# A change to a kernel

A Trainium2 kernel in raw Bass. Each change is traced through the code before it is run; then its result is given, and at the end why.

## The inputs

From the reference program:

~~~python
kernel_name = 'mk_gnn_ffn_d1_gnn_r8_f16b9f'
~~~

The reference program's inputs, by name, type and shape:

~~~text
x: float32 [6250, 256]
src: int32 [100000]
dst: int32 [100000]
edge_weight1: float32 [100000, 1]
L0_gnn_W_src: float32 [256, 256]
L0_gnn_W_dst: float32 [256, 256]
L0_gnn_att_src: float32 [4, 64]
L0_gnn_att_dst: float32 [4, 64]
L0_gnn_bias: float32 [256]
L0_gnn_ln_gamma: float32 [256]
L0_gnn_ln_beta: float32 [256]
L0_gnn_prelu_w: float32 [256]
L0_ffn_Wg: float32 [256, 8]
L0_ffn_bg: float32 [8]
L0_ffn_bias: float32 [8]
L0_ffn_W1: float32 [8, 256, 512]
L0_ffn_b1: float32 [8, 512]
L0_ffn_W2: float32 [8, 512, 256]
L0_ffn_b2: float32 [8, 256]
~~~

## The kernel

This version passes the check below. Parts that the changes do not touch are left out, as marked.

~~~python
import numpy as np
import concourse.bass as bass
from concourse import mybir
from contextlib import ExitStack
F32 = mybir.dt.float32
F32R = mybir.dt.float32r
I32 = mybir.dt.int32
I16 = mybir.dt.int16
BF16 = mybir.dt.bfloat16
ALU = mybir.AluOpType
ACT = mybir.ActivationFunctionType
AX = mybir.AxisListType
P = 128
N, D = 6250, 256
E = 100000
HEADS, HC = 4, 64
NEG_SLOPE, LN_EPS = 0.2, 1e-5
TILES = -(-N // P)
NP_ = TILES * P
PAD_NODE = NP_ - 1
CH = 7
CHUNKS = TILES // CH
ET = 8
SUP = ET * P
NSUP = -(-E // SUP)
EP = NSUP * SUP
ROW = D + HEADS
KD = D // P
NX, HID = 8, 512
KH = HID // P
GT = 4
GROUPS = TILES // GT
PARTS = 3
SLOTS = 4
TINY = 1e-30
assert TILES % CH == 0 and NSUP % SLOTS == 2 and TILES - GROUPS * GT == 1
def hold(engine, semaphore, value, passed):
    engine.wait_ge(semaphore, value)
    engine.sem_inc(passed, 1)
def build_program(nc, x, src_idx, dst_part, dst_row, W_src, W_dst, att_src, att_dst, bias, ln_gamma, ln_beta,
# ... lines 41 to 43 left out
    table = nc.dram_tensor("h_src_table", [NP_, ROW], F32).ap()
    table_tiles = table.rearrange("(t p) c -> p t c", p=P)
    bounds_dram = nc.dram_tensor("bounds_dram", [NSUP, 2], I32).ap()
    dst16 = nc.dram_tensor("dst16", [NSUP, SUP], I16).ap()
    x1_dram = nc.dram_tensor("x1_dram", [NP_, D], F32).ap()
    x1_tiles = x1_dram.rearrange("(t p) d -> p t d", p=P)
    whole = ExitStack()
    with whole:
        def sb(name, shape, dt=F32, ctx=whole):
            return ctx.enter_context(nc.sbuf_tensor(name, shape, dt))
        def ps(name, shape, ctx):
            return ctx.enter_context(nc.psum_tensor(name, shape, F32))
        def sem(name):
            return whole.enter_context(nc.semaphore(name))
# ... lines 58 to 61 left out
        sp_passed, dve_passed, pe_passed, pool_passed = sem("sp_passed"), sem("dve_passed"), sem("pe_passed"), sem("pool_passed")
        acc_ctx = ExitStack()
        with acc_ctx:
            acc = sb("acc", [P, TILES + 1, ROW], F32, acc_ctx)
            edge_ctx = ExitStack()
            node_id = sb("node_id", [P, TILES], F32, edge_ctx)
            col_id = sb("col_id", [P, P], F32, edge_ctx)
            node_parts = sb("node_parts", [P, TILES, PARTS * 2 * HEADS], BF16, edge_ctx)
            block_base = sb("block_base", [P, TILES], F32, edge_ctx)
            dst_f = sb("dst_f", [P, NSUP * ET], F32, edge_ctx)
            with ExitStack() as c:
# ... lines 73 to 93 left out
                lohi = sb("lohi", [NSUP, 2], F32, c)
                lohi_i = sb("lohi_i", [NSUP, 2], I32, c)
                node_id_i = sb("node_id_i", [P, TILES], I32, c)
                col_id_i = sb("col_id_i", [P, P], I32, c)
                ps_T = ps("ps_T", [P, 2, 512], c)
                ps_h = ps("ps_h", [P, 2, 512], c)
                dst_in, rows16_ready, dst16_out = sem("dst_in"), sem("rows16_ready"), sem("dst16_out")
                x_in, w_in, rows_in, table_out = sem("x_in"), sem("w_in"), sem("rows_in"), sem("table_out")
# ... lines 102 to 108 left out
                def _(sp):
                    sp.dma_start(rows[:], dst_row).then_inc(rows_in, 16)
                    sp.dma_start(dst_i[:], dst_part).then_inc(dst_in, 16)
                    with sp.Fori(0, CHUNKS) as g:
                        sp.dma_start(xs[:, bass.ds(g * CH, CH), :], x_tiles[:, bass.ds(g * CH, CH), :]).then_inc(x_in, 16)
                        hold(sp, x_in, g * 16 + 16, sp_passed)
                    sp.wait_ge(rows16_ready, 1)
                    sp.dma_start(dst16, rows16[:]).then_inc(dst16_out, 16)
                    sp.wait_ge(dst16_out, 16)
                    hold(sp, lohi_ready, 1, sp_passed)
                    sp.dma_start(bounds_dram, lohi_i[:]).then_inc(bounds_in, 16)
                    hold(sp, bounds_in, 16, sp_passed)
                    sp.dma_start(bounds[:], bounds_dram[None, :, :]).then_inc(bounds_in, 16)
                    hold(sp, bounds_in, 32, sp_passed)
                    with sp.Fori(0, CHUNKS) as g:
                        hold(sp, h_out, g * CH + CH + 1, sp_passed)
                        sp.dma_start(table_tiles[:, bass.ds(g * CH, CH), :], hs[:, bass.ds(g * CH, CH), :]).then_inc(table_out, 16)
                    hold(sp, table_out, 16 * CHUNKS, sp_passed)
                @block.scalar
                def _(act):
                    act.dma_start(w_aug[:, :, 0:D], W_src.rearrange("(k p) n -> p k n", p=P)).then_inc(w_in, 16)
                    act.dma_start(w_dst[:], W_dst.rearrange("(k p) n -> p k n", p=P)).then_inc(w_in, 16)
                    act.dma_start(att_b[:, 0, :], att_src.partition_broadcast(P)).then_inc(w_in, 16)
                    act.dma_start(att_b[:, 1, :], att_dst.partition_broadcast(P)).then_inc(w_in, 16)
                    act.wait_ge(consts, 1)
                    with act.Fori(0, CHUNKS) as g:
                        act.wait_ge(stats_ready, g + 1)
                        nc.scalar.activation(sd[:], meanvar[:, :, 1], ACT.Sqrt,
                                             bias=eps[:]).then_inc(sd_ready, 1)
                    with act.Fori(0, CHUNKS) as g:
                        act.wait_ge(rstd_ready, g + 1)
                        for j in range(CH):
                            t = g * CH + j
                            act.wait_ge(xT_done, t + 1)
                            nc.scalar.activation(xn[:, j, :], xs[:, bass.ds(t, 1), :], ACT.Identity,
                                                 bias=nmr[:, bass.ds(t, 1)], scale=rstd[:, bass.ds(t, 1)]).then_inc(xn_ready, 1)
                            act.wait_ge(xT_done, t + CH + 1)
                            act.wait_ge(h_done, t + 1)
                            nc.scalar.copy(xnT[:, j, :, :], ps_T[:, j % 2, 0:D]).then_inc(xT_ready, 1)
                @block.gpsimd
                def _(pool):
                    nc.gpsimd.memset(ident[:], 0.0)
                    nc.gpsimd.memset(eps[:], LN_EPS)
                    nc.gpsimd.iota(node_id_i[:], pattern=[[P, TILES]], base=0, channel_multiplier=1)
                    nc.gpsimd.iota(col_id_i[:], pattern=[[1, P]], base=0, channel_multiplier=0)
                    pool.drain()
                    nc.gpsimd.tensor_copy(node_id[:], node_id_i[:])
                    nc.gpsimd.tensor_copy(col_id[:], col_id_i[:])
                    nc.gpsimd.affine_select(out=ident[:], in_=ident[:], compare_op=ALU.not_equal, fill=1.0, base=0,
                                            pattern=[[-1, P]], channel_multiplier=1)
                    pool.drain()
                    nc.gpsimd.memset(gmax_all[:], 0.0).then_inc(consts, 1)
                    nc.gpsimd.memset(acc[:], 0.0)
                    pool.wait_ge(consts, 1)
                    pool.wait_ge(gmax_ready, 1)
                    nc.gpsimd.partition_all_reduce(gmax_all[:], gmax[:], P, bass.bass_isa.ReduceOp.max).then_inc(gmax_done, 1)
                @block.vector
                def _(dve):
                    dve.sem_inc(h_out, 1)
                    dve.wait_ge(w_in, 64)
                    for side, w in ((0, w_aug[:, :, 0:D]), (1, w_dst[:])):
                        nc.vector.tensor_tensor(prod[:], w, att_b[:, side, :].unsqueeze(1).to_broadcast([P, KD, D]), ALU.mult)
                        dve.drain()
                        lo = D + side * HEADS
                        nc.vector.tensor_reduce(w_aug[:, :, lo:lo + HEADS], prod[:].rearrange("p k (h c) -> p k h c", h=HEADS),
                                                AX.X, ALU.add)
                        dve.drain()
                    nc.vector.memset(gmax[:], 0.0).then_inc(w_ready, 1)
# ... lines 177 to 183 left out
                    dve.drain()
                    nc.vector.tensor_scalar(lohi_i[:, 1:2], lohi_i[:, 1:2], 1, None, ALU.add).then_inc(lohi_ready, 1)
                    nc.vector.tensor_copy(rows16[:], rows[:]).then_inc(rows16_ready, 1)
                    dve.wait_ge(dst_in, 16)
                    nc.vector.tensor_copy(dst_f[:], dst_i[:])
                    dve.wait_ge(consts, 1)
                    nc.vector.tensor_scalar(block_base[:], node_id[:], node_id[:, 0:1], None, ALU.subtract)
                    with dve.Fori(0, CHUNKS) as g:
                        dve.wait_ge(x_in, g * 16 + 16)
                        for j in range(CH):
# ... lines 194 to 201 left out
                        nc.vector.scalar_tensor_tensor(out=nmr[:, bass.ds(g * CH, CH)], in0=meanvar[:, :, 0],
                                                       scalar=-1.0, in1=rstd[:, bass.ds(g * CH, CH)], op0=ALU.mult,
                                                       op1=ALU.mult).then_inc(rstd_ready, 1)
                    with dve.Fori(0, CHUNKS) as g:
                        for j in range(CH):
                            t = g * CH + j
                            dve.wait_ge(h_done, t + CH + 1)
                            nc.vector.tensor_copy(hs[:, bass.ds(t, 1), :], ps_h[:, j % 2, 0:ROW])
                            nc.vector.tensor_copy(node_tab[:, bass.ds(t, 1), 0:HEADS],
                                                  ps_h[:, j % 2, ROW:ROW + HEADS]).then_inc(h_out, 1)
                    dve.drain()
                    nc.vector.tensor_reduce(gmax[:], hs[:, :, D:ROW].rearrange("p t h -> p h t"), AX.X, ALU.max).then_inc(gmax_ready, 1)
                    dve.wait_ge(gmax_done, 1)
                    nc.vector.tensor_tensor(shift_z[:], node_tab[:, :, 0:HEADS],
                                            gmax_all[:].unsqueeze(1).to_broadcast([P, TILES, HEADS]), ALU.add)
                    dve.drain()
                    nc.vector.scalar_tensor_tensor(out=node_tab[:, :, HEADS:2 * HEADS], in0=shift_z[:], scalar=NEG_SLOPE,
# ... lines 219 to 227 left out
                    nc.vector.tensor_tensor(part[2], left[:], part[1], ALU.subtract)
                @block.tensor
                def _(pe):
                    pe.sem_inc(xT_done, CH)
                    pe.sem_inc(h_done, CH)
                    pe.wait_ge(consts, 1)
                    pe.wait_ge(w_ready, 1)
                    with pe.Fori(0, CHUNKS) as g:
                        for j in range(CH):
                            t = g * CH + j
                            pe.wait_ge(xn_ready, t + 1)
                            for k in range(KD):
                                i = nc.tensor.transpose(ps_T[:, j % 2, k * P:(k + 1) * P], xn[:, j, k * P:(k + 1) * P], ident[:])
                            i.then_inc(xT_done, 1)
                            pe.wait_ge(xT_ready, t + 1)
                            pe.wait_ge(h_out, t + 1 if j == 0 else t)
                            for k in range(KD):
                                i = nc.tensor.matmul(ps_h[:, j % 2, 0:D + 2 * HEADS], xnT[:, j, k, :], w_aug[:, k, :],
                                                     start=(k == 0), stop=(k == KD - 1))
                            i.then_inc(h_done, 1)
            with edge_ctx:
                with ExitStack() as c:
                    msg = sb("msg", [P, SLOTS, ET, ROW], F32, c)
                    idx = sb("idx", [P, SLOTS, ET], I32, c)
                    row_b = sb("row_b", [P, 2, SUP], I16, c)
                    sel_n = sb("sel_n", [P, 2, SUP // 2], BF16, c)
                    sel_e = sb("sel_e", [P, 2, ET // 2, P], F32, c)
                    edge_tab = sb("edge_tab", [P, ET, 2 * HEADS], F32, c)
                    score = sb("score", [P, 2, ET, HEADS], F32, c)
                    zeros = sb("zeros", [1, PARTS * ET * 2 * HEADS], BF16, c)
                    ps_tab = ps("ps_tab", [P, 2, 512], c)
                    ps_agg = ps("ps_agg", [P, 512], c)
                    idx_in = [sem(f"idx_in{u}") for u in range(SLOTS)]
                    gathered = [sem(f"gathered{u}") for u in range(SLOTS)]
                    row_in = [sem(f"row_in{u}") for u in range(2)]
                    row_used, zeros_ready = sem("row_used"), sem("zeros_ready")
                    seln_ready = [sem(f"seln_ready{h}") for h in range(2)]
                    seln_used = [sem(f"seln_used{h}") for h in range(2)]
                    tab_done, tab_out = sem("tab_done"), sem("tab_out")
                    score_ready, p_ready, msg_ready, msg_used = sem("score_ready"), sem("p_ready"), sem("msg_ready"), sem("msg_used")
                    sele_ready = [sem(f"sele_ready{h}") for h in range(2)]
                    sele_used = [sem(f"sele_used{h}") for h in range(2)]
                    added = sem("added")
                    block = c.enter_context(nc.Block())
                    HALF = ET // 2
                    TURNS = (NSUP - 2) // SLOTS
                    def steps(engine, step):
                        with engine.Fori(0, TURNS) as i:
                            for u in range(SLOTS):
                                step(i * SLOTS + u, u, i, True)
                        for u in range(2):
                            step(TURNS * SLOTS + u, u, TURNS, u == 0)
                    def load_bounds(engine, regs, s):
                        engine.load(regs, bounds[0:1, bass.ds(s, 1), :] if not isinstance(s, int) else bounds[0:1, s, :])
                    def block_range(engine, regs):
                        return engine.snap(regs[0], min_val=0, max_val=TILES - 1), engine.snap(regs[1], min_val=1, max_val=TILES)
                    @block.sync
                    def _(sp):
                        for u in range(SLOTS):
                            sp.dma_start(idx[:, u, :], src_idx[u]).then_inc(idx_in[u], 16)
                        for u in range(2):
                            sp.dma_start(row_b[:, u, :], dst16[u:u + 1, :].partition_broadcast(P)).then_inc(row_in[u], 16)
                        with sp.Fori(0, (NSUP - SLOTS - 2) // SLOTS) as i:
                            for u in range(SLOTS):
                                s = i * SLOTS + u
                                hold(sp, row_used, s + 1, sp_passed)
                                sp.dma_start(row_b[:, u % 2, :], dst16[bass.ds(s + 2, 1), :].partition_broadcast(P)).then_inc(row_in[u % 2], 16)
                                hold(sp, gathered[u], i * (16 * ET) + 16 * ET, sp_passed)
                                sp.dma_start(idx[:, u, :], src_idx[bass.ds(s + SLOTS, 1)].rearrange("a p r -> (a p) r")).then_inc(idx_in[u], 16)
                        for s in range(NSUP - SLOTS - 2, NSUP - 2):
                            sp.wait_ge(row_used, s + 1)
                            sp.dma_start(row_b[:, s % 2, :], dst16[s + 2:s + 3, :].partition_broadcast(P)).then_inc(row_in[s % 2], 16)
                            if s + SLOTS < NSUP:
                                sp.wait_ge(gathered[s % SLOTS], (s // SLOTS + 1) * 16 * ET)
                                sp.dma_start(idx[:, s % SLOTS, :], src_idx[s + SLOTS]).then_inc(idx_in[s % SLOTS], 16)
                    @block.gpsimd
                    def _(pool):
                        def step(s, u, i, more):
                            pool.wait_ge(idx_in[u], i * 16 + 16)
                            hold(pool, msg_used, s + 1, pool_passed)
                            for r in range(ET):
                                nc.gpsimd.indirect_dma_start(
                                    out=msg[:, u, r, :], out_offset=None, in_=table,
                                    in_offset=bass.IndirectOffsetOnAxis(ap=idx[:, u, r:r + 1], axis=0)
                                ).then_inc(gathered[u], 16)
                        steps(pool, step)
                    @block.scalar
                    def _(act):
                        def weigh(s, u):
                            act.wait_ge(score_ready, s + 1)
                            nc.scalar.activation(msg[:, u, :, D:ROW], score[:, u % 2, :, :], ACT.Exp).then_inc(p_ready, 1)
                        def step(s, u, i, more):
                            if more:
                                weigh(s + 1, (u + 1) % SLOTS)
                        weigh(0, 0)
                        steps(act, step)
                    @block.vector
                    def _(dve):
                        nc.vector.memset(zeros[:], 0.0)
                        nc.vector.memset(ps_agg[:], 0.0)
                        dve.drain().then_inc(zeros_ready, 1)
                        npair, epair, b_prev = (dve.alloc_register(n) for n in ("npair", "epair", "b_prev"))
                        now, nxt = ([dve.alloc_register(f"{n}{k}") for k in range(2)] for n in ("now", "next"))
                        dve.reg_mov(npair, 1)
                        dve.reg_mov(epair, 1)
                        dve.reg_mov(b_prev, TILES)
                        def select_nodes(s, u, i, regs):
                            lo, end = block_range(dve, regs)
                            hold(dve, row_in[u % 2], (s // 2 if isinstance(s, int) else i * (SLOTS // 2) + u // 2) * 16 + 16, dve_passed)
                            with dve.Fori(lo, end) as b:
                                n = dve.snap(npair)
                                for h in range(2):
                                    dve.wait_ge(seln_used[h], n)
                                    nc.vector.tensor_scalar(sel_n[:, h, :], row_b[:, u % 2, h * (SUP // 2):(h + 1) * (SUP // 2)],
                                                            node_id[:, bass.ds(b, 1)], None, ALU.is_equal).then_inc(seln_ready[h], 1)
                                dve.reg_add(npair, npair, 1)
                            dve.drain().then_inc(row_used, 1)
                        def scores(s, u, i):
                            sc = score[:, u % 2, :, :]
                            dve.wait_ge(tab_done, s + 1)
                            nc.vector.tensor_reduce(edge_tab[:], ps_tab[:, u % 2, 0:PARTS * ET * 2 * HEADS].rearrange(
                                "p (r k c) -> p r c k", r=ET, k=PARTS), AX.X, ALU.add).then_inc(tab_out, 1)
                            dve.drain()
                            dve.wait_ge(gathered[u], i * (16 * ET) + 16 * ET)
                            nc.vector.tensor_tensor(sc, msg[:, u, :, D:ROW], edge_tab[:, :, 0:HEADS], ALU.add)
                            dve.drain()
                            nc.vector.scalar_tensor_tensor(out=sc, in0=sc, scalar=NEG_SLOPE, in1=sc, op0=ALU.mult, op1=ALU.max)
                            dve.drain()
                            nc.vector.tensor_tensor(sc, sc, edge_tab[:, :, HEADS:2 * HEADS], ALU.subtract).then_inc(score_ready, 1)
                        def add_last():
                            b = dve.snap(b_prev, min_val=0, max_val=TILES)
                            nc.vector.tensor_tensor(acc[:, bass.ds(b, 1), :], acc[:, bass.ds(b, 1), :],
                                                    ps_agg[:, 0:ROW].unsqueeze(1), ALU.add).then_inc(added, 1)
                        def step(s, u, i, more):
                            nu, ni = (u + 1) % SLOTS, i + (u + 1) // SLOTS
                            if more:
                                load_bounds(dve, nxt, s + 1)
                                select_nodes(s + 1, nu, ni, nxt)
                            dve.wait_ge(p_ready, s + 1)
                            h4 = msg[:, u, :, 0:D].rearrange("p r (h c) -> p r h c", h=HEADS)
                            nc.vector.tensor_tensor(h4, h4, msg[:, u, :, D:ROW].unsqueeze(3).to_broadcast([P, ET, HEADS, HC]),
                                                    ALU.mult).then_inc(msg_ready, 1)
                            if more:
                                scores(s + 1, nu, ni)
                            lo, end = block_range(dve, now)
                            with dve.Fori(lo, end) as b:
                                n = dve.snap(epair)
                                for h in range(2):
                                    dve.wait_ge(sele_used[h], n)
                                    if h == 1:
                                        add_last()
                                    dst = dst_f[:, bass.ds(s * ET + h * HALF, HALF)]
                                    nc.vector.scalar_tensor_tensor(
                                        out=sel_e[:, h, :, :], in0=col_id[:].unsqueeze(1).to_broadcast([P, HALF, P]),
                                        scalar=block_base[:, bass.ds(b, 1)], in1=dst.unsqueeze(2).to_broadcast([P, HALF, P]),
                                        op0=ALU.add, op1=ALU.is_equal).then_inc(sele_ready[h], 1)
                                dve.reg_add(epair, epair, 1)
                                dve.reg_mov(b_prev, b)
                            if more:
                                for k in range(2):
                                    dve.reg_mov(now[k], nxt[k])
                        load_bounds(dve, now, 0)
                        select_nodes(0, 0, 0, now)
                        scores(0, 0, 0)
                        steps(dve, step)
                        n = dve.snap(epair)
                        dve.wait_ge(sele_used[1], n)
                        add_last()
                    @block.tensor
                    def _(pe):
                        for h in range(2):
                            pe.sem_inc(seln_used[h], 1)
                            pe.sem_inc(sele_used[h], 1)
                        pe.sem_inc(msg_used, SLOTS)
                        pe.sem_inc(tab_out, 2)
                        pe.wait_ge(zeros_ready, 1)
                        npair, epair = pe.alloc_register("npair"), pe.alloc_register("epair")
                        now, nxt = ([pe.alloc_register(f"{n}{k}") for k in range(2)] for n in ("now", "next"))
                        pe.reg_mov(npair, 1)
                        pe.reg_mov(epair, 1)
                        W = PARTS * 2 * HEADS
                        def tables(s, u, regs):
                            lo, end = block_range(pe, regs)
                            pe.wait_ge(tab_out, s + 1)
                            bank = ps_tab[:, u % 2, 0:ET * W]
                            nc.tensor.matmul(bank, zeros[:, 0:P], zeros[:], start=True, stop=False)
                            with pe.Fori(lo, end) as b:
                                n = pe.snap(npair)
                                for h in range(2):
                                    pe.wait_ge(seln_ready[h], n)
                                    for r in range(HALF):
                                        at = (h * HALF + r) * W
                                        m = nc.tensor.matmul(bank[:, at:at + W], sel_n[:, h, r * P:(r + 1) * P],
                                                             node_parts[:, bass.ds(b, 1), :], start=False, stop=False)
                                    m.then_inc(seln_used[h], 1)
                                pe.reg_add(npair, npair, 1)
                            nc.tensor.matmul(bank, zeros[:, 0:P], zeros[:], start=False, stop=True).then_inc(tab_done, 1)
                        def step(s, u, i, more):
                            if more:
                                load_bounds(pe, nxt, s + 1)
                                tables(s + 1, (u + 1) % SLOTS, nxt)
                            hold(pe, msg_ready, s + 1, pe_passed)
                            lo, end = block_range(pe, now)
                            with pe.Fori(lo, end) as b:
                                n = pe.snap(epair)
                                for h in range(2):
                                    pe.wait_ge(sele_ready[h], n)
                                    if h == 0:
                                        pe.wait_ge(added, n)
                                    for r in range(HALF):
                                        m = nc.tensor.matmul(ps_agg[:, 0:ROW], sel_e[:, h, r, :], msg[:, u, h * HALF + r, :],
                                                             start=(h + r == 0), stop=(h * HALF + r == ET - 1))
                                    m.then_inc(sele_used[h], 1)
                                pe.reg_add(epair, epair, 1)
                            pe.drain().then_inc(msg_used, 1)
                            if more:
                                for k in range(2):
                                    pe.reg_mov(now[k], nxt[k])
                        load_bounds(pe, now, 0)
                        tables(0, 0, now)
                        steps(pe, step)
                with ExitStack() as c:
                    xr = sb("xr", [P, CH, D], F32, c)
                    o = sb("o", [P, CH, D], F32, c)
                    pos = sb("pos", [P, CH, D], F32, c)
                    x1 = sb("x1", [P, CH, D], F32, c)
                    rden = sb("rden", [P, TILES, HEADS], F32, c)
                    vec = sb("vec", [P, 4, D], F32, c)
                    stats = sb("stats4", [P, CH, 6], F32, c)
                    meanvar = sb("meanvar4", [P, CH, 2], F32, c)
                    sd = sb("sd4", [P, CH], F32, c)
                    rstd = sb("rstd4", [P, CH], F32, c)
                    nmr = sb("nmr4", [P, CH], F32, c)
                    vec_in, xr_in, x1_stored = sem("vec_in"), sem("xr_in"), sem("x1_stored")
                    stats_ready, sd_ready, rstd_ready = sem("stats4_ready"), sem("sd4_ready"), sem("rstd4_ready")
                    norm_ready, y_ready, pos_ready, x1_ready, x_added = sem("norm4_ready"), sem("y4_ready"), sem("pos4_ready"), sem("x1_ready"), sem("x4_added")
                    block = c.enter_context(nc.Block())
                    def row(k):
                        return vec[:, k, :].unsqueeze(1).to_broadcast([P, CH, D])
                    @block.sync
                    def _(sp):
                        for k, v in enumerate((bias, ln_gamma, ln_beta, prelu_w)):
                            sp.dma_start(vec[:, k, :], v.partition_broadcast(P)).then_inc(vec_in, 16)
                        with sp.Fori(0, CHUNKS) as g:
                            hold(sp, x1_ready, g + 1, sp_passed)
                            sp.dma_start(xr[:], x_tiles[:, bass.ds(g * CH, CH), :]).then_inc(xr_in, 16)
                            hold(sp, x1_ready, g + 2, sp_passed)
                            sp.dma_start(x1_tiles[:, bass.ds(g * CH, CH), :], x1[:]).then_inc(x1_stored, 16)
                            hold(sp, x1_stored, 16 * g + 32, sp_passed)
                    @block.gpsimd
                    def _(pool):
                        with pool.Fori(0, CHUNKS) as g:
                            pool.wait_ge(xr_in, 16 * g + 16)
                            pool.wait_ge(pos_ready, g + 1)
                            nc.gpsimd.tensor_tensor(xr[:], xr[:], pos[:], ALU.add).then_inc(x_added, 1)
                    @block.scalar
                    def _(act):
                        with act.Fori(0, CHUNKS) as g:
                            act.wait_ge(stats_ready, g + 1)
                            nc.scalar.activation(sd[:], meanvar[:, :, 1], ACT.Sqrt, bias=eps[:]).then_inc(sd_ready, 1)
                            act.wait_ge(rstd_ready, g + 1)
                            for j in range(CH):
                                i = nc.scalar.activation(o[:, j, :], o[:, j, :], ACT.Identity, bias=nmr[:, j:j + 1], scale=rstd[:, j:j + 1])
                            i.then_inc(norm_ready, 1)
                            act.wait_ge(y_ready, g + 1)
                            nc.scalar.activation(pos[:], o[:], ACT.Relu).then_inc(pos_ready, 1)
                    @block.vector
                    def _(dve):
                        dve.sem_inc(x1_ready, 1)
                        dve.sem_inc(x1_stored, 16)
                        nc.vector.tensor_scalar(rden[:], acc[:, 0:TILES, D:ROW], TINY, None, ALU.max)
                        dve.drain()
                        nc.vector.reciprocal(rden[:], rden[:])
                        dve.drain()
                        dve.wait_ge(vec_in, 64)
                        with dve.Fori(0, CHUNKS) as g:
                            dve.drain()
                            nc.vector.tensor_tensor(o[:].rearrange("p t (h c) -> p t h c", h=HEADS),
                                                    acc[:, bass.ds(g * CH, CH), 0:D].rearrange("p t (h c) -> p t h c", h=HEADS),
                                                    rden[:, bass.ds(g * CH, CH), :].unsqueeze(3).to_broadcast([P, CH, HEADS, HC]), ALU.mult)
                            dve.drain()
                            nc.vector.tensor_tensor(o[:], o[:], row(0), ALU.add)
                            dve.drain()
                            for j in range(CH):
                                nc.vector.bn_stats(stats[:, j, :], o[:, j, :])
                            dve.drain()
                            for j in range(CH):
                                i = nc.vector.bn_aggr(meanvar[:, j, :], stats[:, j, :])
                            i.then_inc(stats_ready, 1)
                            dve.wait_ge(sd_ready, g + 1)
                            nc.vector.reciprocal(rstd[:], sd[:])
                            dve.drain()
                            nc.vector.scalar_tensor_tensor(out=nmr[:], in0=meanvar[:, :, 0], scalar=-1.0, in1=rstd[:],
                                                           op0=ALU.mult, op1=ALU.mult).then_inc(rstd_ready, 1)
                            dve.wait_ge(norm_ready, g + 1)
                            nc.vector.tensor_tensor(o[:], o[:], row(1), ALU.mult)
                            dve.drain()
                            nc.vector.tensor_tensor(o[:], o[:], row(2), ALU.add).then_inc(y_ready, 1)
                            dve.wait_ge(pos_ready, g + 1)
                            nc.vector.scalar_tensor_tensor(out=o[:], in0=o[:], scalar=0.0, in1=row(3), op0=ALU.min, op1=ALU.mult)
                            dve.drain()
                            dve.wait_ge(x_added, g + 1)
                            dve.wait_ge(x1_stored, 16 * g + 16)
                            nc.vector.tensor_tensor(x1[:], xr[:], o[:], ALU.add).then_inc(x1_ready, 1)
        with ExitStack() as c:
            w1h = sb("w1h", [P, NX, KD, HID], F32R, c)
# ... lines 534 to 566 left out
            combT = sb("combT", [NX, GT, P], F32, c)
            ps_h = ps("ps_h5", [P, KH, 512], c)
            ps_y = ps("ps_y5", [P, GT, 512], c)
            small_in, raw_in, raw_used = sem("small_in"), [sem("raw_in0"), sem("raw_in1")], sem("raw_used")
            ramp_ready, b1T_done, b1T_ready, weights_ready = sem("ramp_ready"), sem("b1T_done"), sem("b1T_ready"), sem("weights_ready")
# ... lines 572 to 579 left out
            HU = NX * KH
            block = c.enter_context(nc.Block())
            def groups(engine, body):
                with engine.Fori(0, GROUPS) as g:
                    body(g, g * GT, GT, (g % 2) * GT, g * (NX * GT))
                body(GROUPS, GROUPS * GT, 1, (GROUPS % 2) * GT, GROUPS * NX * GT)
            @block.sync
            def _(sp):
                sp.dma_start(wg[:], Wg.rearrange("(k p) n -> p k n", p=P)).then_inc(small_in, 16)
                sp.dma_start(gate_b[:, 0, :], bg.partition_broadcast(P)).then_inc(small_in, 16)
                sp.dma_start(gate_b[:, 1, :], gbias.partition_broadcast(P)).then_inc(small_in, 16)
                sp.dma_start(b1_rows[:], b1.rearrange("e (k p) -> (e k) p", p=P)).then_inc(small_in, 16)
                sp.dma_start(b2_sb[:], b2).then_inc(small_in, 16)
                for g in range(2):
                    sp.dma_start(y[:, g * GT:(g + 1) * GT, :], x1_tiles[:, g * GT:(g + 1) * GT, :]).then_inc(x1_in, 16)
                    hold(sp, x1_in, 16 * g + 16, sp_passed)
                with sp.Fori(0, NX) as e:
                    hold(sp, raw_used, 2 * e + 1, sp_passed)
                    sp.dma_start(raw[:, 0, :].rearrange("p (k n) -> p k n", k=KD),
                                 W1[bass.ds(e, 1)].rearrange("a (k p) n -> p (a k) n", p=P)).then_inc(raw_in[0], 16)
                    hold(sp, raw_used, 2 * e + 2, sp_passed)
                    sp.dma_start(raw[:, 1, :].rearrange("p (k n) -> p k n", k=KH),
                                 W2[bass.ds(e, 1)].rearrange("a (k p) n -> p (a k) n", p=P)).then_inc(raw_in[1], 16)
                def store(g, slot, tile, tiles):
                    sp.dma_start(out_tiles[:, bass.ds(tile, tiles), :] if not isinstance(tile, int) else out_tiles[:, tile:tile + tiles, :],
                                 y[:, bass.ds(slot, tiles), :] if not isinstance(slot, int) else y[:, slot:slot + tiles, :]
                                 ).then_inc(y_out, 16)
                    hold(sp, y_out, 16 * g + 16, sp_passed)
                with sp.Fori(0, GROUPS - 2) as g:
                    hold(sp, y_added, g * (NX * GT) + NX * GT, sp_passed)
                    store(g, (g % 2) * GT, g * GT, GT)
                    sp.dma_start(y[:, bass.ds((g % 2) * GT, GT), :], x1_tiles[:, bass.ds(g * GT + 2 * GT, GT), :]).then_inc(x1_in, 16)
                for g in (GROUPS - 2, GROUPS - 1):
                    hold(sp, y_added, (g + 1) * NX * GT, sp_passed)
                    store(g, (g % 2) * GT, g * GT, GT)
                    if g == GROUPS - 2:
                        slot = (GROUPS % 2) * GT
                        sp.dma_start(y[:, slot:slot + 1, :], x1_tiles[:, GROUPS * GT:TILES, :]).then_inc(x1_in, 16)
                hold(sp, y_added, GROUPS * NX * GT + NX, sp_passed)
                store(GROUPS, (GROUPS % 2) * GT, GROUPS * GT, 1)
            @block.gpsimd
            def _(pool):
                nc.gpsimd.iota(ramp_i[:], pattern=[[0, GT], [1, NX]], base=-NX, channel_multiplier=0)
                pool.drain()
                nc.gpsimd.tensor_copy(ramp[:], ramp_i[:]).then_inc(ramp_ready, 1)
            @block.scalar
            def _(act):
                act.wait_ge(b1T_done, 1)
                nc.scalar.copy(b1T[:], ps_y[:, 0, 0:NX * KH]).then_inc(b1T_ready, 1)
                def body(g, tile, tiles, slot, ybase):
                    cols = tiles * P
                    act.wait_ge(stats_ready, g + 1)
                    nc.scalar.activation(sd[:, 0:tiles], meanvar[:, 0:tiles, 1], ACT.Sqrt, bias=eps[:]).then_inc(sd_ready, 1)
                    act.wait_ge(rstd_ready, g + 1)
                    for j in range(tiles):
                        i = nc.scalar.activation(xn[:, j, :], y[:, bass.ds(slot + j, 1), :] if not isinstance(slot, int) else y[:, slot + j, :],
                                                 ACT.Identity, bias=nmr[:, j:j + 1], scale=rstd[:, j:j + 1])
                    i.then_inc(xn_ready, 1)
                    act.wait_ge(xT_done, g + 1)
                    for k in range(KD):
                        nc.scalar.copy(xTh[:, k, 0:cols], ps_h[:, k, 0:cols]).then_inc(xh_ready, 1)
                    act.wait_ge(gap_ready, g + 1)
                    nc.scalar.activation(wts[:, 1, 0:tiles], gap[:, 0:tiles], ACT.Exp).then_inc(e_ready, 1)
                    act.wait_ge(combT_done, g + 1)
                    nc.scalar.copy(combT[:, 0:tiles, :], ps_h[0:NX, 3, 0:cols]).then_inc(combT_ready, 1)
                    for n in range(HU):
                        act.wait_ge(h_done, g * HU + n + 1)
                        act.wait_ge(hT_ready, g * HU + n + 1)
                        nc.scalar.activation(h32[:, n % KH, 0:cols], ps_h[:, n % KH, 0:cols], ACT.Relu,
                                             bias=b1T[:, n:n + 1]).then_inc(h_out, 1)
                groups(act, body)
            @block.vector
            def _(dve):
# ... lines 653 to 668 left out
                def body(g, tile, tiles, slot, ybase):
                    cols = tiles * P
                    def yt(j):
                        return y[:, slot + j, :] if isinstance(slot, int) else y[:, bass.ds(slot + j, 1), :].rearrange("p a d -> p (a d)")
# ... lines 673 to 691 left out
                    def wide(v):
                        return v.unsqueeze(2).to_broadcast([P, tiles, NX])
# ... lines 694 to 723 left out
                    dve.drain()
                    nc.vector.tensor_tensor(comb[:, 0:tiles, :], pick[:, 0, 0:tiles, :], pick[:, 1, 0:tiles, :], ALU.add).then_inc(comb_ready, 1)
                    for j in range(tiles):
                        if j == 0:
# ... lines 728 to 731 left out
                    def split(e):
                        for k in range(KH):
                            n = e * KH + k
                            dve.wait_ge(h_out, g * HU + n + 1)
                            if k < KH - 1:
                                dve.wait_ge(w2_done, g * (NX * (KH - 1)) + e * (KH - 1) + k + 1)
                            else:
                                dve.wait_ge(y_done, ybase + e * tiles + 1)
                            nc.vector.tensor_copy(hh[:, k, 0:cols], h32[:, k, 0:cols])
                            dve.drain()
                            nc.vector.tensor_tensor(hl[:, k, 0:cols], h32[:, k, 0:cols], hh[:, k, 0:cols].bitcast(F32),
                                                    ALU.subtract).then_inc(hT_ready, 1)
                    split(0)
                    for e in range(NX):
                        if e + 1 < NX:
                            split(e + 1)
                        for j in range(tiles):
                            dve.wait_ge(y_done, ybase + e * tiles + j + 2)
                            nc.vector.scalar_tensor_tensor(out=yt(j), in0=ps_y[:, j, 0:D], scalar=comb[:, j, e:e + 1], in1=yt(j),
                                                           op0=ALU.mult, op1=ALU.add).then_inc(y_added, 1)
                groups(dve, body)
            @block.tensor
            def _(pe):
                pe.sem_inc(w2_done, KH - 1)
                pe.sem_inc(y_done, 1)
                pe.wait_ge(small_in, 80)
                nc.tensor.transpose(ps_y[:, 0, 0:NX * KH], b1_rows[:], ident[0:NX * KH, 0:NX * KH]).then_inc(b1T_done, 1)
                pe.wait_ge(b1T_ready, 1)
                pe.wait_ge(weights_ready, 1)
                def three(out_, ah, al, bh, bl, start, stop):
                    nc.tensor.matmul(out_, ah, bh, start=start, stop=False)
                    nc.tensor.matmul(out_, ah, bl, start=False, stop=False)
                    return nc.tensor.matmul(out_, al, bh, start=False, stop=stop)
# ... lines 765 to 786 left out
                    def first_layer(e):
                        for m in range(KH):
                            n = e * KH + m
                            if e > 0:
                                pe.wait_ge(h_out, g * HU + n - KH + 1)
                            for k in range(KD):
                                i = three(ps_h[:, m, 0:cols], w1h[:, e, k, m * P:(m + 1) * P], w1l[:, e, k, m * P:(m + 1) * P],
                                          xTh[:, k, 0:cols], xTl[:, k, 0:cols], k == 0, k == KD - 1)
                            i.then_inc(h_done, 1)
# ... lines 796 to 816 left out
def kernel(**inputs):
# ... lines 818 to 824 left out
    dst = np.full(EP, PAD_NODE, np.int32)
# ... lines 826 to 840 left out
    args = [nc.dram_tensor(k, v.shape, mybir.dt.from_np(v.dtype), kind="ExternalInput").ap() for k, v in arrays.items()]
    args.append(nc.dram_tensor("out_x", (NP_, D), F32, kind="ExternalOutput").ap())
# ... lines 843 to 846 left out
~~~

## The check

Each version is built for the chip and then run in the instruction-level simulator with its race detector on. The run must end, and the outputs must be finite and agree with the reference within bounds. A version can fail by a data race, a semaphore race, a deadlock, NaN or inf, wrong values, a read of memory that it has not written, or a refusal by the build. The simulator fills memory that was never written with NaN and refuses most reads of bytes that still belong to an earlier tile.

## Change 1, to the kernel above

~~~diff
--- before.py
+++ after.py
@@ -250,24 +250,22 @@
                     msg = sb("msg", [P, SLOTS, ET, ROW], F32, c)
                     idx = sb("idx", [P, SLOTS, ET], I32, c)
                     row_b = sb("row_b", [P, 2, SUP], I16, c)
-                    sel_n = sb("sel_n", [P, 2, SUP // 2], BF16, c)
-                    sel_e = sb("sel_e", [P, 2, ET // 2, P], F32, c)
+                    sel_n = sb("sel_n", [P, 2, 2, SUP // 2], BF16, c)
+                    sel_e = sb("sel_e", [P, 2, 2, ET // 2, P], F32, c)
                     edge_tab = sb("edge_tab", [P, ET, 2 * HEADS], F32, c)
                     score = sb("score", [P, 2, ET, HEADS], F32, c)
                     zeros = sb("zeros", [1, PARTS * ET * 2 * HEADS], BF16, c)
                     ps_tab = ps("ps_tab", [P, 2, 512], c)
-                    ps_agg = ps("ps_agg", [P, 512], c)
+                    ps_agg = ps("ps_agg", [P, 2, 512], c)
                     idx_in = [sem(f"idx_in{u}") for u in range(SLOTS)]
                     gathered = [sem(f"gathered{u}") for u in range(SLOTS)]
                     row_in = [sem(f"row_in{u}") for u in range(2)]
                     row_used, zeros_ready = sem("row_used"), sem("zeros_ready")
                     seln_ready = [sem(f"seln_ready{h}") for h in range(2)]
-                    seln_used = [sem(f"seln_used{h}") for h in range(2)]
                     tab_done, tab_out = sem("tab_done"), sem("tab_out")
                     score_ready, p_ready, msg_ready, msg_used = sem("score_ready"), sem("p_ready"), sem("msg_ready"), sem("msg_used")
                     sele_ready = [sem(f"sele_ready{h}") for h in range(2)]
-                    sele_used = [sem(f"sele_used{h}") for h in range(2)]
-                    added = sem("added")
+                    seln_used, agg_done = sem("seln_used"), sem("agg_done")
                     block = c.enter_context(nc.Block())
                     HALF = ET // 2
                     TURNS = (NSUP - 2) // SLOTS
@@ -323,24 +321,28 @@
                         steps(act, step)
                     @block.vector
                     def _(dve):
+                        dve.sem_inc(msg_used, SLOTS - 1)
                         nc.vector.memset(zeros[:], 0.0)
                         nc.vector.memset(ps_agg[:], 0.0)
                         dve.drain().then_inc(zeros_ready, 1)
                         npair, epair, b_prev = (dve.alloc_register(n) for n in ("npair", "epair", "b_prev"))
                         now, nxt = ([dve.alloc_register(f"{n}{k}") for k in range(2)] for n in ("now", "next"))
-                        dve.reg_mov(npair, 1)
-                        dve.reg_mov(epair, 1)
+                        dve.reg_mov(npair, 0)
+                        dve.reg_mov(epair, 0)
                         dve.reg_mov(b_prev, TILES)
                         def select_nodes(s, u, i, regs):
                             lo, end = block_range(dve, regs)
-                            hold(dve, row_in[u % 2], (s // 2 if isinstance(s, int) else i * (SLOTS // 2) + u // 2) * 16 + 16, dve_passed)
-                            with dve.Fori(lo, end) as b:
-                                n = dve.snap(npair)
+                            def select(b):
                                 for h in range(2):
-                                    dve.wait_ge(seln_used[h], n)
-                                    nc.vector.tensor_scalar(sel_n[:, h, :], row_b[:, u % 2, h * (SUP // 2):(h + 1) * (SUP // 2)],
+                                    nc.vector.tensor_scalar(sel_n[:, u % 2, h, :], row_b[:, u % 2, h * (SUP // 2):(h + 1) * (SUP // 2)],
                                                             node_id[:, bass.ds(b, 1)], None, ALU.is_equal).then_inc(seln_ready[h], 1)
                                 dve.reg_add(npair, npair, 1)
+                            hold(dve, row_in[u % 2], (s // 2 if isinstance(s, int) else i * (SLOTS // 2) + u // 2) * 16 + 16, dve_passed)
+                            select(lo)
+                            with dve.If(end > lo + 1):
+                                with dve.Fori(lo + 1, end) as b:
+                                    hold(dve, seln_used, dve.snap(npair), dve_passed)
+                                    select(b)
                             dve.drain().then_inc(row_used, 1)
                         def scores(s, u, i):
                             sc = score[:, u % 2, :, :]
@@ -354,10 +356,11 @@
                             nc.vector.scalar_tensor_tensor(out=sc, in0=sc, scalar=NEG_SLOPE, in1=sc, op0=ALU.mult, op1=ALU.max)
                             dve.drain()
                             nc.vector.tensor_tensor(sc, sc, edge_tab[:, :, HEADS:2 * HEADS], ALU.subtract).then_inc(score_ready, 1)
-                        def add_last():
+                        def add_last(bank):
+                            dve.wait_ge(agg_done, dve.snap(epair) + 1)
                             b = dve.snap(b_prev, min_val=0, max_val=TILES)
-                            nc.vector.tensor_tensor(acc[:, bass.ds(b, 1), :], acc[:, bass.ds(b, 1), :],
-                                                    ps_agg[:, 0:ROW].unsqueeze(1), ALU.add).then_inc(added, 1)
+                            return nc.vector.tensor_tensor(acc[:, bass.ds(b, 1), :], acc[:, bass.ds(b, 1), :],
+                                                           ps_agg[:, bank, 0:ROW].unsqueeze(1), ALU.add)
                         def step(s, u, i, more):
                             nu, ni = (u + 1) % SLOTS, i + (u + 1) // SLOTS
                             if more:
@@ -367,44 +370,44 @@
                             h4 = msg[:, u, :, 0:D].rearrange("p r (h c) -> p r h c", h=HEADS)
                             nc.vector.tensor_tensor(h4, h4, msg[:, u, :, D:ROW].unsqueeze(3).to_broadcast([P, ET, HEADS, HC]),
                                                     ALU.mult).then_inc(msg_ready, 1)
+                            def select(b):
+                                for h in range(2):
+                                    dst = dst_f[:, bass.ds(s * ET + h * HALF, HALF)]
+                                    nc.vector.scalar_tensor_tensor(
+                                        out=sel_e[:, u % 2, h, :, :], in0=col_id[:].unsqueeze(1).to_broadcast([P, HALF, P]),
+                                        scalar=block_base[:, bass.ds(b, 1)], in1=dst.unsqueeze(2).to_broadcast([P, HALF, P]),
+                                        op0=ALU.add, op1=ALU.is_equal).then_inc(sele_ready[h], 1)
+                            lo, end = block_range(dve, now)
+                            select(lo)
+                            add_last((u + 1) % 2).then_inc(msg_used, 1)
+                            dve.reg_add(epair, epair, 1)
+                            dve.reg_mov(b_prev, lo)
+                            with dve.If(end > lo + 1):
+                                with dve.Fori(lo + 1, end) as b:
+                                    dve.drain()
+                                    add_last(u % 2)
+                                    select(b)
+                                    dve.reg_add(epair, epair, 1)
+                                    dve.reg_mov(b_prev, b)
                             if more:
                                 scores(s + 1, nu, ni)
-                            lo, end = block_range(dve, now)
-                            with dve.Fori(lo, end) as b:
-                                n = dve.snap(epair)
-                                for h in range(2):
-                                    dve.wait_ge(sele_used[h], n)
-                                    if h == 1:
-                                        add_last()
-                                    dst = dst_f[:, bass.ds(s * ET + h * HALF, HALF)]
-                                    nc.vector.scalar_tensor_tensor(
-                                        out=sel_e[:, h, :, :], in0=col_id[:].unsqueeze(1).to_broadcast([P, HALF, P]),
-                                        scalar=block_base[:, bass.ds(b, 1)], in1=dst.unsqueeze(2).to_broadcast([P, HALF, P]),
-                                        op0=ALU.add, op1=ALU.is_equal).then_inc(sele_ready[h], 1)
-                                dve.reg_add(epair, epair, 1)
-                                dve.reg_mov(b_prev, b)
-                            if more:
                                 for k in range(2):
                                     dve.reg_mov(now[k], nxt[k])
                         load_bounds(dve, now, 0)
                         select_nodes(0, 0, 0, now)
                         scores(0, 0, 0)
                         steps(dve, step)
-                        n = dve.snap(epair)
-                        dve.wait_ge(sele_used[1], n)
-                        add_last()
+                        dve.drain()
+                        add_last((NSUP - 1) % 2)
                     @block.tensor
                     def _(pe):
-                        for h in range(2):
-                            pe.sem_inc(seln_used[h], 1)
-                            pe.sem_inc(sele_used[h], 1)
-                        pe.sem_inc(msg_used, SLOTS)
+                        pe.sem_inc(agg_done, 1)
                         pe.sem_inc(tab_out, 2)
                         pe.wait_ge(zeros_ready, 1)
                         npair, epair = pe.alloc_register("npair"), pe.alloc_register("epair")
                         now, nxt = ([pe.alloc_register(f"{n}{k}") for k in range(2)] for n in ("now", "next"))
-                        pe.reg_mov(npair, 1)
-                        pe.reg_mov(epair, 1)
+                        pe.reg_mov(npair, 0)
+                        pe.reg_mov(epair, 0)
                         W = PARTS * 2 * HEADS
                         def tables(s, u, regs):
                             lo, end = block_range(pe, regs)
@@ -412,15 +415,15 @@
                             bank = ps_tab[:, u % 2, 0:ET * W]
                             nc.tensor.matmul(bank, zeros[:, 0:P], zeros[:], start=True, stop=False)
                             with pe.Fori(lo, end) as b:
+                                pe.reg_add(npair, npair, 1)
                                 n = pe.snap(npair)
                                 for h in range(2):
                                     pe.wait_ge(seln_ready[h], n)
                                     for r in range(HALF):
                                         at = (h * HALF + r) * W
-                                        m = nc.tensor.matmul(bank[:, at:at + W], sel_n[:, h, r * P:(r + 1) * P],
+                                        m = nc.tensor.matmul(bank[:, at:at + W], sel_n[:, u % 2, h, r * P:(r + 1) * P],
                                                              node_parts[:, bass.ds(b, 1), :], start=False, stop=False)
-                                    m.then_inc(seln_used[h], 1)
-                                pe.reg_add(npair, npair, 1)
+                                m.then_inc(seln_used, 1)
                             nc.tensor.matmul(bank, zeros[:, 0:P], zeros[:], start=False, stop=True).then_inc(tab_done, 1)
                         def step(s, u, i, more):
                             if more:
@@ -429,17 +432,14 @@
                             hold(pe, msg_ready, s + 1, pe_passed)
                             lo, end = block_range(pe, now)
                             with pe.Fori(lo, end) as b:
+                                pe.reg_add(epair, epair, 1)
                                 n = pe.snap(epair)
                                 for h in range(2):
                                     pe.wait_ge(sele_ready[h], n)
-                                    if h == 0:
-                                        pe.wait_ge(added, n)
                                     for r in range(HALF):
-                                        m = nc.tensor.matmul(ps_agg[:, 0:ROW], sel_e[:, h, r, :], msg[:, u, h * HALF + r, :],
+                                        m = nc.tensor.matmul(ps_agg[:, u % 2, 0:ROW], sel_e[:, u % 2, h, r, :], msg[:, u, h * HALF + r, :],
                                                              start=(h + r == 0), stop=(h * HALF + r == ET - 1))
-                                    m.then_inc(sele_used[h], 1)
-                                pe.reg_add(epair, epair, 1)
-                            pe.drain().then_inc(msg_used, 1)
+                                m.then_inc(agg_done, 1)
                             if more:
                                 for k in range(2):
                                     pe.reg_mov(now[k], nxt[k])
~~~

### Trace

1. Hunks in order.
   - Allocations: `sel_n` and `sel_e` gain a parity dimension, and `ps_agg` becomes `[P, 2, 512]`. `seln_used` becomes one semaphore, `agg_done` is new, and `sele_used` and `added` go.
   - DVE start: `msg_used` gets SLOTS - 1 from DVE, and `npair` and `epair` start at 0.
   - `select_nodes`: the first block is peeled without a wait, and the rest sit under `dve.If` with one `seln_used` wait each.
   - `add_last(bank)`: it waits on `agg_done` and reads `ps_agg[:, bank]`.
   - DVE `step`: `select(lo)`, then `add_last((u + 1) % 2)` with the `msg_used` increment, then the loop, then `scores`. The tail is a drain and an `add_last`.
   - PE start: `agg_done` gets 1, and the registers start at 0.
   - PE `tables` and `step`: the register is added before the snap, there is one increment per block, and the closing drain goes.

2. Space and shapes. PSUM: `ps_tab` takes 2 banks and `ps_agg` 2 banks of 2 KiB, so 4 of 8. Each matmul output `ps_agg[:, u % 2, 0:ROW]` is 260 fp32 = 1040 bytes inside one bank. SBUF grows by 2048 bytes (`sel_n`) and 4096 bytes (`sel_e`). Beside `acc` at 52000 and `msg` at 33280 bytes per partition that is small. `sel_e[:, u % 2, h, r, :]` is [P, 128], and `sel_n[:, u % 2, h, r*P:(r+1)*P]` is [P, 128], as the matmuls need. `memset(ps_agg[:])` covers both banks in fp32, which DVE may write.

3. `agg_done` count. PE gives 1, then 1 per block, so after block n it stands at n + 1. DVE waits `epair + 1`. Step 0: `epair` = 0, the wait is ≥ 1, and bank (0+1)%2 = 1 is read, which holds zeros from the memset. `b_prev` = TILES = 49 is the spare row of `acc`. Then `epair` = 1 and `b_prev` = lo. If step 0 has a second block, the wait is ≥ 2, which means block 1 finished, and bank 0 is read. Step 1: with `epair` = m after step 0, the wait is ≥ m + 1 and bank (1+1)%2 = 0 is read, the bank of step 0. At u = 0 of a later turn the previous slot is 3, bank 1, and (0+1)%2 = 1 agrees. Tail: NSUP = 98, the last step has u = 1, and (98-1)%2 = 1. Every block is added once, into its own row.

4. `sel_e` reuse. Does `select(lo)` of step s overwrite a buffer still read by PE? Its parity was last used by the final block of step s-2. The first `add_last` of step s-1 waited for exactly that block, earlier on DVE. For s = 0 and 1 the buffer is fresh. In the loop, `add_last(u % 2)` waits for the preceding block before `select(b)` writes. Both cases are ordered.

5. `ps_agg` reuse without `added`. Can PE start block lo+1 in bank u%2 while `add_last(u % 2)` still reads it? PE waits `sele_ready[0] >= n`, and that increment sits on the select issued directly after the add, with no explicit drain between. The Trainium skill's VectorE page says the next op does not start until the pipe empties, and its PSUM page calls the VectorE queue strict FIFO. The PSUM source of the add is therefore consumed before the select completes and increments. The VectorE page warns that this DRAIN is not a data-visibility fence for a following DVE read. Here the concern is a finished PSUM read before another engine's write, so that warning does not reach it. In the first phase, the `hs` copy out of `ps_h` is likewise released by the increment on the following `node_tab` copy, so the checker accepts this chain.

6. First block of step s in bank s%2. Its old content came from step s-2 and is read by the first `add_last` of step s-1. Then `scores(s)` runs with drains, and `sele_ready` for step s follows. While the first `add_last` of step s reads bank (s+1)%2, PE may be writing bank s%2, so there is no bank collision. PE reaches bank (s+1)%2 again only after the selects of step s+1.

7. `acc` read-after-write on DVE. Consecutive adds may hit the same row. Loop adds have `dve.drain()` in front. Between the last add of step s and the first add of step s+1 lie the drains in `scores(s + 1)`. Step 97 has no `scores`, but its own first add follows the drains of step 96's `scores(97)`. The tail add has an explicit drain. Closed.

8. `msg_used`. DVE gives 3, then 1 per step on the first add. Pool needs s + 1 for slot s%4. At s = 3 it needs 4, so step 0's add. At s = 4 it needs 5, so step 1's add, which waited for all of step 0's blocks: slot 0 is free. In general, s = 40 needs 38 adds, so steps 0 to 37, and step 37's add waits for step 36, the prior user of slot 0. DVE's own reads of that slot come earlier, and ACT's write is covered by `p_ready`. The removed PE drain is replaced by the increment on the last matmul, and the skill's TensorE page says MATMULs complete in program order.

9. `sel_n`. The peeled select for step s writes parity s%2, last read by `tables(s-2)`. `select_nodes(s)` runs in DVE step s-1, after `scores(s-1)` has waited `tab_done >= s`, which follows even `tables(s-1)`. For later blocks, with `npair` = k after k pairs, the wait `seln_used >= k` matches PE's one increment per pair after both halves. PE's n starts at 1, and DVE's per-half increments match. `row_b` is read only after the `row_in` hold, because `select(lo)` comes after it, and `row_used` follows the drain.

10. Deadlock. DVE in step s, with several blocks for s+1, needs PE in `tables(s+1)`. PE gets there after step s-1's blocks, whose selects DVE has issued. `tab_out >= s + 2` needs s scores beyond the initial 2, and `scores(0..s-1)` are done. DVE's in-step loop waits on PE blocks of step s, which need `msg_ready` s+1 (issued before `select(lo)`) and the completed `tables(s+1)`. `scores(s + 1)` needs gather s+1, so `msg_used` s+2, so s-1 adds, and s+1 exist. ACT's `weigh(s+1)` needs only that score. No cycle.

11. Moving `scores` after the block loop changes no data: it touches slot u+1, `edge_tab` and the other score parity, whose ACT reader was waited through `p_ready`. `lo` and `end` come from `now`, which is updated at the step's end on both engines. The peeled block assumes a nonempty range. `lohi_i[:, 1:2]` gets 1 added, so end ≥ lo + 1 for sorted destinations, with padding node 6271 last. The sort itself is not in the printed lines.

12. The If. `end > lo + 1` skips a one-block range. Otherwise the loop runs lo+1 to end-1, at most index 48, inside `node_id` and `block_base`. PE's loop over the full range gives the same number of blocks. Whether the builder's register supply and comparison form suffice cannot be read from the printed lines.

13. Weighing. No certain fault emerged. The riskiest new access is PE's start matmul into bank u%2 after `add_last(u % 2)`, closed by `sele_ready[0]` from the later DVE select. The next riskiest is slot reuse through `msg_used` with 3 initial units, closed by the `agg_done` wait in the first add. The forecast is a pass, with the residue in builder limits on registers and the order chain of step 5.

Verdict before the run: it passes the check (chance of passing: 85 in 100).

### Result

The version passed the check.

## Why change 1 passed

A near version failed with a data race:

~~~text
RaceCondition: Single-core race (core 0)
READ(acc) without proper synchronization with prior op WRITE(acc) which is DVE instruction #386, but this READ is only synchronized with DVE instructions through #385.
Prior Instruction I-1422 : DVE TensorTensor out=[dt.float32@acc_set:R[DVE_tmp_1427][[13000, 128], [1, 260]]] in=[dt.float32@acc_set:R[DVE_tmp_1427][[13000, 128], [1, 260]], dt.float32@ps_agg_set+512:[[1024, 128], [1, 260]]] op=AluOpType.add  update:S[msg_used]++1
[cut]
~~~

From that version to this one:

~~~diff
--- before.py
+++ after.py
@@ -385,4 +385,5 @@
                             with dve.If(end > lo + 1):
                                 with dve.Fori(lo + 1, end) as b:
+                                    dve.drain()
                                     add_last(u % 2)
                                     select(b)
@@ -397,4 +398,5 @@
                         scores(0, 0, 0)
                         steps(dve, step)
+                        dve.drain()
                         add_last((NSUP - 1) % 2)
                     @block.tensor
~~~

The weakest place is `acc`. The first `add_last((u + 1) % 2).then_inc(msg_used, 1)` writes a row, and the first `add_last(u % 2)` of the loop reads `acc` next. Their rows coincide when the old `b_prev` equals `lo`. The wait on `agg_done` cannot order them: it covers block `lo`, whose `select(lo)` was issued before the first add.

The `dve.drain()` heading the loop body does order them. The near version lacks it. Its message names the prior write by `update:S[msg_used]++1` and by `ps_agg_set+512`, bank 1, so u is even. The reader is cut, but is likely that step's first loop add, since for even u `scores(s + 1)`, with its drains, precedes the next step's add.

Before the change, `added` went to PE, PE waited for it before its matmuls, and DVE then waited on `sele_used`. That round trip through PE ordered the adds; the change removes it.

The rule comes from the message (a read "only synchronized with DVE instructions through #385") and from the Trainium skill's VectorE page: the automatic DRAIN does not make a same-engine read-after-write safe. The simulator pass says nothing about the chip.

The trace in hindsight. Step 7 decided it: "Loop adds have `dve.drain()` in front" names the line whose absence failed. Step 13 ranked the PSUM chain and slot reuse as riskiest instead.

Step 5 is false at "the next op does not start until the pipe empties". The same VectorE page adds that a next op that is not held starts earlier, and the add and select shown keep the same start partition. Its conclusion holds for this simulator run, with PE released by the later select's increment; on the chip, not run.

The other numbers recount correctly, among them 38 adds for s = 40 and 52000 bytes for `acc`. Step 12 left the register supply and comparison form open; the result settles both for these inputs.

To carry over. When a change removes a semaphore round trip through another engine, check consecutive same-engine read-modify-writes it used to order. A wait on work released before the earlier write does not cover that write.
